# A change to a kernel

A Trainium2 kernel in Tile for eight cores. Each change is traced through the code before it is run; then its result is given, and at the end why.

## The reference

~~~python
import numpy as np
import jax
import jax.numpy as jnp
def _softmax(x, axis=-1):
    return jax.nn.softmax(x, axis=axis)
def _gelu(x):
    return jax.nn.gelu(x, approximate=True)
def _silu(x):
    return jax.nn.silu(x)
def _sigmoid(x):
    return jax.nn.sigmoid(x)
def _layernorm(x, axis=-1, eps=1e-05):
    m = jnp.mean(x, axis=axis, keepdims=True)
    v = jnp.var(x, axis=axis, keepdims=True)
    return (x - m) / jnp.sqrt(v + eps)
def _scatter_add(tgt, idx, src, axis=0):
    return tgt.at[idx].add(src)
def _segment_sum(src, seg, n):
    return jax.ops.segment_sum(src, seg, n)
kernel_name = 'mk_adaln_ffn_d1_seqx_r8_3888e0'
def setup_float32(seed: int=0):
    np.random.seed(seed)
    _w = jnp.asarray
    def _rec_inputs():
        import jax
        import jax.numpy as jnp
        _rk = jax.random.key(0)
        x = 7.22e-05 + 1 * jax.random.normal(jax.random.fold_in(_rk, 1), (8, 128, 256), jnp.float32)
        _lenS = 128 - jax.random.randint(jax.random.fold_in(_rk, 7), (8,), 0, max(1, 128 // 4) + 1, jnp.int32)
        _lenS2 = 128 - jax.random.randint(jax.random.fold_in(_rk, 8), (8,), 0, max(1, 128 // 4) + 1, jnp.int32)
        cond_2048 = jax.random.bernoulli(jax.random.fold_in(_rk, 11), 0.8975, (8, 256)).astype(jnp.float32)
        return (x, cond_2048)
    x, cond_2048 = _rec_inputs()
    def _L0_cond_setup():
        import jax, jax.numpy as jnp
        import numpy as np
        import math
        D_MODEL = 128
        NUM_HEAD = 16
        NEG_INF = -1e+30
        key = jax.random.key(0)
        k_x, k_m, k_q, k_k, k_v = jax.random.split(key, 5)
        B, C, T = (4, D_MODEL, 256)
        x = jax.random.normal(k_x, (B, C, T), dtype=jnp.float32)
        mask = (jax.random.uniform(k_m, (B, T)) < 0.9).astype(jnp.float32)
        limit = math.sqrt(6.0 / (C + C))
        Wq = jax.random.uniform(k_q, (C, C), minval=-limit, maxval=limit, dtype=jnp.float32)
        Wk = jax.random.uniform(k_k, (C, C), minval=-limit, maxval=limit, dtype=jnp.float32)
        Wv = jax.random.uniform(k_v, (C, C), minval=-limit, maxval=limit, dtype=jnp.float32)
        b = jnp.zeros((1,), dtype=jnp.float32)
        return {'x': x, 'mask': mask, 'Wq': Wq, 'Wk': Wk, 'Wv': Wv, 'b': b}
    _L0_cond_all = _L0_cond_setup()
    _L0_cond_in = {k: v for k, v in _L0_cond_all.items() if k in ('Wq', 'Wk', 'Wv', 'b')}
    del _L0_cond_all
    def _L0_ffn_setup():
        import jax, jax.numpy as jnp
        import numpy as np
        EPS = 1e-05
        RMS_EPS = 1e-06
        def activation_quant(x, num_bits=8):
            qn = -2 ** (num_bits - 1)
            qp = 2 ** (num_bits - 1) - 1
            xf = x.astype(jnp.float32)
            s = qp / jnp.clip(jnp.max(jnp.abs(xf), axis=-1, keepdims=True), EPS, None)
            return (jnp.clip(jnp.round(xf * s), qn, qp) / s).astype(x.dtype)
        def weight_quant(w):
            wf = w.astype(jnp.float32)
            s = 1.0 / jnp.clip(jnp.mean(jnp.abs(wf)), EPS, None)
            return (jnp.clip(jnp.round(wf * s), -1.0, 1.0) / s).astype(w.dtype)
        def bit_linear(x, w):
            qx = x + jax.lax.stop_gradient(activation_quant(x) - x)
            qw = w + jax.lax.stop_gradient(weight_quant(w) - w)
            return jnp.einsum('bsh,oh->bso', qx, qw)
        def rms_norm(x, weight, eps=RMS_EPS):
            xf = x.astype(jnp.float32)
            var = jnp.mean(xf * xf, axis=-1, keepdims=True)
            return weight * (xf * jax.lax.rsqrt(var + eps)).astype(x.dtype)
        key = jax.random.key(0)
        k1, k2, k3, k4 = jax.random.split(key, 4)
        B, S, H, I = (2, 256, 256, 1024)
        scale = 1.0 / np.sqrt(H)
        return {'x': jax.random.normal(k1, (B, S, H), dtype=jnp.float32), 'w_gate': jax.random.normal(k2, (I, H), dtype=jnp.float32) * scale, 'w_up': jax.random.normal(k3, (I, H), dtype=jnp.float32) * scale, 'w_down': jax.random.normal(k4, (H, I), dtype=jnp.float32) * (1.0 / np.sqrt(I)), 'ln_weight': jnp.ones((I,), dtype=jnp.float32)}
    _L0_ffn_all = _L0_ffn_setup()
    _L0_ffn_in = {k: v for k, v in _L0_ffn_all.items() if k in ('w_gate', 'w_up', 'w_down', 'ln_weight')}
    del _L0_ffn_all
    return {'x': x, 'cond_2048': cond_2048, 'L0_cond_Wq': _L0_cond_in['Wq'], 'L0_cond_Wk': _L0_cond_in['Wk'], 'L0_cond_Wv': _L0_cond_in['Wv'], 'L0_cond_b': _L0_cond_in['b'], 'L0_ffn_w_gate': _L0_ffn_in['w_gate'], 'L0_ffn_w_up': _L0_ffn_in['w_up'], 'L0_ffn_w_down': _L0_ffn_in['w_down'], 'L0_ffn_ln_weight': _L0_ffn_in['ln_weight']}
def reference_float32(x, cond_2048, L0_cond_Wq, L0_cond_Wk, L0_cond_Wv, L0_cond_b, L0_ffn_w_gate, L0_ffn_w_up, L0_ffn_w_down, L0_ffn_ln_weight):
    import jax
    import jax.numpy as jnp
    def _L0_cond_ref(x, mask, Wq, Wk, Wv, b):
        import jax, jax.numpy as jnp
        import numpy as np
        import math
        D_MODEL = 128
        NUM_HEAD = 16
        NEG_INF = -1e+30
        B, C, T = x.shape
        H = NUM_HEAD
        Dh = C // H
        def proj(W):
            y = jnp.einsum('oc,bct->bto', W, x)
            return y.reshape(B, T, H, Dh).transpose(0, 2, 1, 3)
        Q, K, V = (proj(Wq), proj(Wk), proj(Wv))
        att = jnp.einsum('bhqd,bhkd->bhqk', Q, K) * (1.0 / math.sqrt(Dh))
        att = att + b[0]
        m = mask[:, None, None, :]
        att = att * m + (1.0 - m) * NEG_INF
        att = jax.nn.softmax(att, axis=-1)
        y = jnp.einsum('bhqk,bhkd->bhqd', att, V)
        y = y.transpose(0, 2, 1, 3).reshape(B, T, C)
        return y.transpose(0, 2, 1)
    def _L0_ffn_ref(x, w_gate, w_up, w_down, ln_weight):
        import jax, jax.numpy as jnp
        import numpy as np
        EPS = 1e-05
        RMS_EPS = 1e-06
        def activation_quant(x, num_bits=8):
            qn = -2 ** (num_bits - 1)
            qp = 2 ** (num_bits - 1) - 1
            xf = x.astype(jnp.float32)
            s = qp / jnp.clip(jnp.max(jnp.abs(xf), axis=-1, keepdims=True), EPS, None)
            return (jnp.clip(jnp.round(xf * s), qn, qp) / s).astype(x.dtype)
        def weight_quant(w):
            wf = w.astype(jnp.float32)
            s = 1.0 / jnp.clip(jnp.mean(jnp.abs(wf)), EPS, None)
            return (jnp.clip(jnp.round(wf * s), -1.0, 1.0) / s).astype(w.dtype)
        def bit_linear(x, w):
            qx = x + jax.lax.stop_gradient(activation_quant(x) - x)
            qw = w + jax.lax.stop_gradient(weight_quant(w) - w)
            return jnp.einsum('bsh,oh->bso', qx, qw)
        def rms_norm(x, weight, eps=RMS_EPS):
            xf = x.astype(jnp.float32)
            var = jnp.mean(xf * xf, axis=-1, keepdims=True)
            return weight * (xf * jax.lax.rsqrt(var + eps)).astype(x.dtype)
        h = jax.nn.silu(bit_linear(x, w_gate)) * bit_linear(x, w_up)
        h = rms_norm(h, ln_weight)
        return bit_linear(h, w_down)
    x = x + _L0_ffn_ref(_L0_cond_ref(x, cond_2048, L0_cond_Wq, L0_cond_Wk, L0_cond_Wv, L0_cond_b), L0_ffn_w_gate, L0_ffn_w_up, L0_ffn_w_down, L0_ffn_ln_weight)
    return x
_drawn_inputs = setup_float32
def setup_float32(seed=0):
    import zlib
    import numpy as np
    out = dict(_drawn_inputs(seed))
    spreads = {'L0_ffn_ln_weight': (1.0, 0.2)}
    factors = {}
    for name, (base, spread) in spreads.items():
        noise = np.random.default_rng([zlib.crc32(name.encode()), seed]).standard_normal(out[name].shape)
        drawn = base * np.exp(spread * noise) if base else spread * noise
        out[name] = jnp.asarray(drawn.astype(out[name].dtype))
    for name, factor in factors.items():
        out[name] = (out[name] * factor).astype(out[name].dtype)
    return out
def setup_inputs():
    return {k: jnp.asarray(v).astype(jnp.bfloat16) for k, v in setup_float32(0).items()}
def reference(**inputs):
    out = reference_float32(**{k: v.astype(jnp.float32) for k, v in inputs.items()})
    return jax.tree.map(lambda v: v.astype(jnp.bfloat16), out)
~~~

## The kernel

This version passes the check below.

~~~python
import math
import concourse.bass as bass
import concourse.tile as tile
from concourse import mybir
from concourse.libnrt import CoreAddress, get_dma_mask_from_physical, logical_to_physical_core_id
BF = mybir.dt.bfloat16
F16 = mybir.dt.float16
F32 = mybir.dt.float32
ALU = mybir.AluOpType
ACT = mybir.ActivationFunctionType
AX = mybir.AxisListType
MAGIC = 1536.0
ALLC = ("core_a", "core_b", "hbm")
GROUPS = [list(range(8))]
SC = 1.0 / math.sqrt(8.0)
def input_shard_spec():
    return {
        "x": (ALLC, None, None),
        "cond_2048": (ALLC, None),
        "L0_ffn_w_gate": (ALLC, None),
        "L0_ffn_w_up": (ALLC, None),
        "L0_ffn_w_down": (None, ALLC),
    }
def kernel(tc: tile.TileContext, ins: dict, outs: list) -> None:
    nc = tc.nc
    out = outs[0]
    ET = mybir.EngineType
    with (
        tc.sbuf_pool(name="sb", bufs=1) as sb,
        tc.sbuf_pool(name="pp", bufs=5) as pp,
        tc.psum_pool(name="ps_t", bufs=1) as ps_t,
        tc.manual_schedule(),
    ):
        def t(shape, dt, name):
            return sb.tile(shape, dt, name=name)
        wk, wq, wv = (t([128, 128], BF, n) for n in ("wk", "wq", "wv"))
        xs = t([128, 256], BF, "xs")
        wg, wu = t([128, 256], BF, "wg"), t([128, 256], BF, "wu")
        wd = t([128, 2, 128], BF, "wd")
        mk = t([128, 2], BF, "mk")
        mrow = t([128, 256], BF, "mrow")
        lnw = t([128, 1024], BF, "lnw")
        every = t([128, 8, 3], F32, "every")
        qg, qu, qd = (t([128, 8, 256], BF, n) for n in ("qg", "qu", "qd"))
        allres = t([128, 8, 256], BF, "allres")
        nc.sync.dma_start(out=wk[:], in_=ins["L0_cond_Wk"][:, :])
        nc.sync.dma_start(out=wq[:], in_=ins["L0_cond_Wq"][:, :])
        nc.sync.dma_start(out=xs[:], in_=ins["x"][0, :, :])
        nc.sync.dma_start(out=wv[:], in_=ins["L0_cond_Wv"][:, :])
        nc.sync.dma_start(out=mk[:], in_=ins["cond_2048"][0, :].rearrange("(t p) -> p t", p=128))
        nc.sync.dma_start(out=wg[:], in_=ins["L0_ffn_w_gate"][:, :])
        nc.sync.dma_start(out=wu[:], in_=ins["L0_ffn_w_up"][:, :])
        nc.sync.dma_start(out=wd[:], in_=ins["L0_ffn_w_down"][:, :].rearrange("(t p) i -> p t i", p=128))
        nc.sync.dma_start(out=lnw[:], in_=ins["L0_ffn_ln_weight"][:].unsqueeze(0).broadcast_to([128, 1024]))
        nc.sync.dma_start(out=mrow[:], in_=ins["cond_2048"][0, :].unsqueeze(0).broadcast_to([128, 256]))
        onesb = t([128, 512], BF, "onesb")
        ones = t([128, 128], F32, "ones")
        dmy = t([128, 1], F32, "dmy")
        nc.vector.memset(onesb[:], 1.0)
        nc.vector.memset(ones[:], 1.0)
        nc.scalar.activation(dmy[:], ones[:, 0:1], ACT.Exp)
        ident, identh = t([128, 128], BF, "ident"), t([128, 128], F16, "identh")
        nc.gpsimd.affine_select(out=ident[:], in_=onesb[:, 0:128], pattern=[[-1, 128]], compare_op=ALU.is_equal,
                                fill=0.0, base=0, channel_multiplier=1)
        bm, bm0 = t([128, 8], F32, "bm"), t([128, 16], F32, "bm0")
        bm1, bo = t([128, 16], F32, "bm1"), t([128, 16], BF, "bo")
        nc.gpsimd.affine_select(out=bm0[:], in_=ones[:, 0:16], pattern=[[-8, 16]], compare_op=ALU.is_ge,
                                fill=0.0, base=0, channel_multiplier=1)
        nc.gpsimd.affine_select(out=bm1[:], in_=bm0[:], pattern=[[8, 16]], compare_op=ALU.is_ge,
                                fill=0.0, base=7, channel_multiplier=-1)
        nc.vector.tensor_tensor(bm[:], bm1[:, 0:8], bm1[:, 8:16], ALU.add)
        ph_m = t([128, 1], F32, "ph_m")
        nc.gpsimd.memset(ph_m[:], -0.5)
        nc.gpsimd.tensor_copy(bo[:], bm1[:])
        nc.gpsimd.tensor_copy(identh[:], ident[:])
        nc.gpsimd.memset(allres[:], 0.0)
        pw_ = ps_t.tile([128, 512], F32, name="warm", tag="d")
        def warm(n, cols=128):
            for _ in range(n):
                nc.tensor.matmul(pw_[:, 0:cols], lhsT=onesb[:, 0:128], rhs=onesb[:, 0:cols], start=True, stop=True)
        yn = t([128, 2, 128], BF, "yn")
        mean = t([128, 3], F32, "mean")
        with tc.collective(replica_groups=GROUPS, shared_outs=[every[:], qg[:], qu[:], qd[:], allres[:]], sems=5) as cc:
            with tc.psum_pool(name="ps_s", bufs=2) as ps_s:
                warm(13)
                pTk = ps_t.tile([128, 128], BF, name="pTk", tag="c")
                nc.tensor.transpose(pTk[:], wk[:], ident[:])
                wkT, wqT, wvT = (t([128, 128], BF, n) for n in ("wkT", "wqT", "wvT"))
                nc.vector.tensor_copy(wkT[:], pTk[:])
                warm(3)
                pTq = ps_s.tile([128, 128], BF, name="pTq", tag="ps")
                nc.tensor.transpose(pTq[:], wq[:], ident[:])
                nc.scalar.activation(wqT[:], pTq[:], ACT.Copy)
                warm(2)
                pK = ps_t.tile([128, 256], F32, name="pK", tag="b")
                pQ = ps_t.tile([128, 256], F32, name="pQ", tag="a")
                nc.tensor.matmul(pK[:], lhsT=wkT[:], rhs=xs[:], start=True, stop=True)
                nc.tensor.matmul(pQ[:], lhsT=wqT[:], rhs=xs[:], start=True, stop=True)
                kT, qT = t([128, 256], BF, "kT"), t([128, 256], BF, "qT")
                km = t([128, 8, 256], BF, "km")
                nc.vector.tensor_scalar(km[:, 0, :], pK[:], bm[:, 0:1], None, ALU.mult)
                nc.scalar.activation(qT[:], pQ[:], ACT.Copy)
                pTv = ps_t.tile([128, 128], BF, name="pTv", tag="c")
                nc.tensor.transpose(pTv[:], wv[:], ident[:])
                warm(5)
                nc.vector.tensor_copy(kT[:], pK[:])
                nc.vector.tensor_copy(wvT[:], pTv[:])
                pe_tiles, ps_tiles = {}, {}
                def mask_k(eng, u):
                    eng.tensor_scalar(km[:, u, :], kT[:], bm[:, u : u + 1], 1.0, ALU.mult, ALU.mult)
                def s_mm(u):
                    ps = ps_s.tile([128, 2, 2, 256], F32, name="ps", tag="ps")
                    ps_tiles[u] = ps
                    for k in range(2):
                        for r in range(2):
                            nc.tensor.matmul(ps[:, r, k, :], lhsT=km[64 * r : 64 * r + 64, u, k * 128 : (k + 1) * 128],
                                             rhs=qT[64 * r : 64 * r + 64, :], start=True, stop=True, tile_position=(64 * r, 0))
                def s_exp(u):
                    pe = pp.tile([128, 2, 2, 256], BF, name="pe")
                    pe_tiles[u] = pe
                    nc.scalar.activation(pe[:], ps_tiles[u][:], ACT.Exp, scale=SC)
                va = t([128, 2, 16, 9], BF, "va")
                def s_pv(u, py):
                    for r in range(2):
                        for qt in range(2):
                            for k in range(2):
                                nc.tensor.matmul(py[:, qt, r, u if u < 6 else u - 6, :],
                                                 lhsT=pe_tiles[u][:, r, k, qt * 128 : (qt + 1) * 128],
                                                 rhs=va[:, k, 8 * r + u, :], start=(k == 0), stop=(k == 1))
                s_mm(0)
                s_exp(0)
                mask_k(nc.vector, 1)
                warm(3)
                mkf = t([128, 2], F32, "mkf")
                nc.gpsimd.tensor_copy(mkf[:], mk[:])
                for k in range(2):
                    nc.gpsimd.tensor_copy(va[:, k, :, 8:9], mk[:, k : k + 1].unsqueeze(2).broadcast_to([128, 16, 1]))
                mask_k(nc.gpsimd, 4)
                mask_k(nc.gpsimd, 5)
                pv = ps_t.tile([128, 2, 128], F32, name="pv", tag="b")
                for k in range(2):
                    nc.tensor.matmul(pv[:, k, :], lhsT=xs[:, k * 128 : (k + 1) * 128], rhs=wvT[:], start=True, stop=True)
                s_mm(1)
                s_exp(1)
                part, parts = t([128, 3], F32, "part"), t([128, 3], F32, "parts")
                nc.vector.tensor_reduce(part[:, 0:1], wg[:], axis=AX.X, op=ALU.add, apply_absolute_value=True)
                nc.vector.tensor_reduce(part[:, 1:2], wu[:], axis=AX.X, op=ALU.add, apply_absolute_value=True)
                mask_k(nc.vector, 2)
                nc.vector.tensor_reduce(part[:, 2:3], wd[:].rearrange("p a b -> p (a b)"), axis=AX.X, op=ALU.add, apply_absolute_value=True)
                pw = ps_t.tile([128, 768], BF, name="pw", tag="c")
                for i, w in enumerate((wg, wu)):
                    for k in range(2):
                        nc.tensor.transpose(pw[:, i * 256 + k * 128 : i * 256 + (k + 1) * 128], w[:, k * 128 : (k + 1) * 128], ident[:])
                for k in range(2):
                    nc.tensor.transpose(pw[:, 512 + k * 128 : 512 + (k + 1) * 128], wd[:, k, :], ident[:])
                psum_ = ps_t.tile([128, 3], F32, name="psum_", tag="a")
                nc.tensor.matmul(psum_[:], lhsT=ones[:], rhs=part[:], start=True, stop=True)
                nc.vector.tensor_copy(parts[:], psum_[:])
                cc.remote_dma_broadcast_einops(every[:], parts[:], remote_sem=cc.sems[0], repeat="R p f -> S p R f")
                mask_k(nc.vector, 3)
                for k in range(2):
                    nc.vector.tensor_scalar(va[:, k, :, 0:8], pv[:, k, :].rearrange("p (h d) -> p h d", d=8), mkf[:, k : k + 1], None, ALU.mult)
                sqk = t([128, 2, 256], BF, "sqk")
                nc.gpsimd.tensor_tensor(sqk[:, 0, :], kT[:], kT[:], ALU.mult)
                nc.gpsimd.tensor_tensor(sqk[:, 1, :], qT[:], qT[:], ALU.mult)
                mask_k(nc.gpsimd, 6)
                mask_k(nc.gpsimd, 7)
                chk, nbm = t([128, 2], F32, "chk"), t([128, 2], F32, "nbm")
                nc.gpsimd.tensor_tensor(nbm[:], mkf[:], mkf[:], ALU.mult)
                nc.gpsimd.tensor_tensor(nbm[:], nbm[:], mkf[:], ALU.subtract)
                nc.gpsimd.tensor_tensor(nbm[:], nbm[:], nbm[:], ALU.mult)
                nc.gpsimd.tensor_tensor(chk[:, 0:1], nbm[:, 0:1], nbm[:, 1:2], ALU.add)
                nc.gpsimd.tensor_tensor(chk[:, 1:2], mkf[:, 0:1], mkf[:, 1:2], ALU.add)
                cc.wait_inc(cc.sems[0], 16, acquire=[every[:]])
                py = ps_t.tile([128, 2, 2, 6, 9], F32, name="py", tag="a")
                s_mm(2)
                s_exp(2)
                warm(1, 384)
                tot, thr, nthr = (t([128, 3], F32, n) for n in ("tot", "thr", "nthr"))
                neg, tern = t([128, 768], BF, "neg"), t([128, 768], BF, "tern")
                nc.vector.tensor_reduce(tot[:], every[:].rearrange("p a b -> p b a"), axis=AX.X, op=ALU.add)
                nc.vector.tensor_scalar(mean[:], tot[:], 1.0 / 262144.0, 1e-5, ALU.mult, ALU.max)
                nc.vector.tensor_scalar(nthr[:], mean[:], -0.5, None, ALU.mult)
                nc.vector.tensor_scalar(thr[:], mean[:], 0.5, None, ALU.mult)
                def ternary(i, dst):
                    s = slice(i * 256, (i + 1) * 256)
                    nc.vector.tensor_scalar(neg[:, s], pw[:, s], nthr[:, i : i + 1], None, ALU.is_lt)
                    nc.vector.scalar_tensor_tensor(tern[:, s], pw[:, s], thr[:, i : i + 1], neg[:, s], ALU.is_gt, ALU.subtract)
                    cc.remote_dma_broadcast_einops(dst[:], tern[:, s], remote_sem=cc.sems[1 + i], repeat="R p f -> S p R f")
                ternary(0, qg)
                s_mm(3)
                s_exp(3)
                s_pv(0, py)
                warm(1, 384)
                s_mm(4)
                s_exp(4)
                s_pv(1, py)
                pn = ps_t.tile([16, 2, 256], F32, name="pn", tag="b")
                nc.tensor.matmul(pn[:], lhsT=bo[:], rhs=sqk[:], start=True, stop=True)
                mx, bad = t([16, 2], F32, "mx"), t([16, 1], F32, "bad")
                nc.vector.tensor_reduce(mx[:], pn[:], axis=AX.X, op=ALU.max)
                nc.vector.tensor_scalar(bad[:], mx[:, 0:1], mx[:, 1:2], 32768.0, ALU.mult, ALU.is_gt)
                ternary(1, qu)
                ternary(2, qd)
                for i, dst in enumerate((qg, qu, qd)):
                    cc.wait_inc(cc.sems[1 + i], 16, acquire=[dst[:]])
                s_mm(5)
                s_exp(5)
                s_pv(2, py)
                warm(1, 384)
                s_mm(6)
                s_exp(6)
                pf = ps_t.tile([1, 2], F32, name="pf", tag="b")
                nc.tensor.matmul(pf[:, 0:1], lhsT=ones[0:16, 0:1], rhs=bad[:], start=True, stop=False)
                nc.tensor.matmul(pf[:, 0:1], lhsT=ones[:, 0:1], rhs=chk[:, 0:1], start=False, stop=True)
                nc.tensor.matmul(pf[:, 1:2], lhsT=ones[:, 0:1], rhs=chk[:, 1:2], start=True, stop=True)
                s_pv(3, py)
                warm(1, 384)
                none, fli = t([1, 1], F32, "none"), t([1, 1], mybir.dt.int32, "fli")
                nc.vector.tensor_scalar(none[:], pf[:, 1:2], 0.5, None, ALU.is_lt)
                nc.vector.tensor_scalar(fli[:], pf[:, 0:1], none[:], 0.0, ALU.add, ALU.is_gt)
                s_mm(7)
                s_exp(7)
                s_pv(4, py)
                s_pv(5, py)
                warm(1, 384)
                flag = nc.values_load(fli[0:1, 0:1], engines=[ET.PE, ET.Activation, ET.DVE], min_val=0, max_val=1,
                                      skip_runtime_bounds_check_because="the result of a comparison")
                py2 = ps_t.tile([128, 2, 2, 2, 9], F32, name="py2", tag="b")
                s_pv(6, py2)
                ynv = yn[:].rearrange("p q (r j d) -> p (q r) j d", j=8, d=8)
                def norm(src, js):
                    n = js.stop - js.start
                    rc = t([128, 4, n, 1], F32, "rc%d" % n)
                    sv = src[:].rearrange("p q r j d -> p (q r) j d")
                    nc.vector.reciprocal(rc[:], sv[:, :, :, 8:9])
                    nc.vector.tensor_tensor(ynv[:, :, js, :], sv[:, :, :, 0:8], rc[:].broadcast_to([128, 4, n, 8]), ALU.mult)
                def exact():
                    vr = t([128, 2, 16, 9], BF, "vr")
                    nm, mb = t([128, 256], F32, "nm"), t([128, 256], F32, "mb")
                    pv_ = ps_t.tile([128, 2, 128], F32, name="pv_", tag="c")
                    for k in range(2):
                        nc.tensor.matmul(pv_[:, k, :], lhsT=xs[:, k * 128 : (k + 1) * 128], rhs=wvT[:], start=True, stop=True)
                    nc.vector.memset(vr[:], 1.0)
                    for k in range(2):
                        nc.vector.tensor_copy(vr[:, k, :, 0:8], pv_[:, k, :].rearrange("p (h d) -> p h d", d=8))
                    nc.vector.tensor_scalar(nm[:], mrow[:], SC, None, ALU.mult)
                    nc.vector.tensor_scalar(mb[:], mrow[:], -1.0, 1e30, ALU.add, ALU.mult)
                    sm, pr, mm = t([128, 2, 256], F32, "sm"), t([128, 2, 256], BF, "pr"), t([128, 2], F32, "mm")
                    prT, rx = t([128, 2, 2, 128], BF, "prT"), t([128, 2, 1], F32, "rx")
                    for h in range(16):
                        r, u = h // 8, h % 8
                        ps = ps_s.tile([128, 2, 512], F32, name="psx", tag="ps")
                        for q in range(2):
                            nc.tensor.matmul(ps[:, 0, q * 256 : (q + 1) * 256], lhsT=qT[64 * r : 64 * r + 64, q * 128 : (q + 1) * 128],
                                             rhs=km[64 * r : 64 * r + 64, u, :], start=True, stop=True, tile_position=(64 * r, 0))
                        for q in range(2):
                            nc.vector.tensor_tensor(sm[:, q, :], ps[:, 0, q * 256 : (q + 1) * 256], nm[:], ALU.mult)
                            nc.vector.tensor_tensor(sm[:, q, :], sm[:, q, :], mb[:], ALU.add)
                        nc.vector.tensor_reduce(mm[:], sm[:], axis=AX.X, op=ALU.max, negate=True)
                        for q in range(2):
                            nc.scalar.activation(pr[:, q, :], sm[:, q, :], ACT.Exp, bias=mm[:, q : q + 1])
                        pt = ps_t.tile([128, 2, 2, 128], BF, name="pt", tag="c")
                        for q in range(2):
                            for k in range(2):
                                nc.tensor.transpose(pt[:, k, q, :], pr[:, q, k * 128 : (k + 1) * 128], ident[:])
                        nc.vector.tensor_copy(prT[:], pt[:])
                        px = ps[:, 1, 0:18].rearrange("p (q e) -> p q e", e=9)
                        for q in range(2):
                            for k in range(2):
                                nc.tensor.matmul(px[:, q, :], lhsT=prT[:, k, q, :], rhs=vr[:, k, h, :], start=(k == 0), stop=(k == 1))
                        nc.vector.reciprocal(rx[:], px[:, :, 8:9])
                        nc.vector.tensor_tensor(yn[:, :, 8 * h : 8 * h + 8], px[:, :, 0:8], rx[:].broadcast_to([128, 2, 8]), ALU.mult)
                norm(py, slice(0, 6))
                s_pv(7, py2)
                norm(py2, slice(6, 8))
                with tc.If(flag != 0, preferred_fallthrough_block=False):
                    exact()
            nc.scalar.activation(dmy[:], ones[:, 0:1], ACT.Silu)
            pyt = ps_t.tile([128, 256], BF, name="pyt", tag="c")
            warm(4)
            for q in range(2):
                nc.tensor.transpose(pyt[:, q * 128 : (q + 1) * 128], yn[:, q, :], ident[:])
            warm(14)
            am, dx, sx = (t([128, 1], F32, n) for n in ("am", "dx", "sx"))
            nc.vector.tensor_reduce(am[:], pyt[:], axis=AX.X, op=ALU.max, apply_absolute_value=True)
            nc.vector.tensor_scalar(dx[:], am[:], 1e-5, 1.0 / 127.0, ALU.max, ALU.mult)
            nc.vector.reciprocal(sx[:], dx[:])
            xm = t([128, 256], F16, "xm")
            xqT = t([128, 256], BF, "xqT")
            nc.vector.tensor_scalar(xm[:], pyt[:], sx[:], MAGIC, ALU.mult, ALU.add)
            pxt = ps_t.tile([128, 256], F16, name="pxt", tag="c")
            for k in range(2):
                nc.tensor.transpose(pxt[:, k * 128 : (k + 1) * 128], xm[:, k * 128 : (k + 1) * 128], identh[:])
            warm(4)
            nc.vector.tensor_scalar(xqT[:], pxt[:], MAGIC, None, ALU.subtract)
            ag, au, au32, aue, aumd = (t([128, 1], F32, n) for n in ("ag", "au", "au32", "aue", "aumd"))
            nc.gpsimd.tensor_tensor(ag[:], mean[:, 0:1], dx[:], ALU.mult)
            nc.gpsimd.tensor_tensor(au[:], mean[:, 1:2], dx[:], ALU.mult)
            nc.gpsimd.tensor_scalar(au32[:], au[:], 1.0 / 32.0, 1.0, ALU.mult, ALU.mult)
            nc.gpsimd.tensor_tensor(aumd[:], mean[:, 2:3], au[:], ALU.mult)
            nc.gpsimd.tensor_scalar(aue[:], au[:], 127.0, 1e5, ALU.mult, ALU.mult)
            si, hp, hl, sq = (t([128, 1024], BF, n) for n in ("si", "hp", "hl", "sq"))
            ss = t([128, 2], F32, "ss")
            with tc.psum_pool(name="ps_f", bufs=1, reuse_waits="tile") as ps_f:
                pgu = {}
                R = [(0, 2), (2, 5), (5, 8)]
                C = [slice(a * 128, b * 128) for a, b in R]
                for c, (r0, r1) in enumerate(R):
                    for w, src in enumerate((qg, qu)):
                        pool, tag = (ps_t, "ab"[w]) if c == 0 else (ps_f, None)
                        n = r1 - r0
                        pg = pool.tile([128, 512], F32, name="pgu%d%d" % (c, w), **({"tag": tag} if tag else {}))
                        pgu[c, w] = pg[:, 0 : n * 128]
                        for k in range(2):
                            nc.tensor.matmul(pg[:, 0 : n * 128].rearrange("p (a b) -> p a b", b=128), lhsT=xqT[:, k * 128 : (k + 1) * 128],
                                             rhs=src[:, r0:r1, k * 128 : (k + 1) * 128], start=(k == 0), stop=(k == 1))
                for c in range(3):
                    nc.scalar.activation(si[:, C[c]], pgu[c, 0], ACT.Silu, scale=ag[:])
                for c in range(3):
                    nc.vector.tensor_tensor(hp[:, C[c]], si[:, C[c]], pgu[c, 1], ALU.mult)
                    if c == 0:
                        nc.vector.tensor_tensor(hl[:, C[c]], hp[:, C[c]], lnw[:, C[c]], ALU.mult)
                C01 = slice(0, 640)
                nc.scalar.activation(sq[:, C01], hp[:, C01], ACT.Square, scale=au32[:], accum_out=ss[:, 0:1])
                nc.scalar.activation(sq[:, C[2]], hp[:, C[2]], ACT.Square, scale=au32[:], accum_out=ss[:, 1:2])
                for c in (1, 2):
                    nc.vector.tensor_tensor(hl[:, C[c]], hp[:, C[c]], lnw[:, C[c]], ALU.mult)
                sse, v, r_, lim, ro = (t([128, 1], F32, n) for n in ("sse", "v", "r_", "lim", "ro"))
                nc.gpsimd.tensor_scalar(sse[:], ss[:, 0:1], 1.0, 1e-6, ALU.mult, ALU.add)
                nc.gpsimd.tensor_tensor(v[:], sse[:], ss[:, 1:2], ALU.add)
                nc.gpsimd.tensor_tensor(r_[:], v[:], ph_m[:], ALU.pow)
                nc.gpsimd.tensor_tensor(lim[:], r_[:], aue[:], ALU.mult)
                nc.gpsimd.tensor_tensor(ro[:], r_[:], aumd[:], ALU.mult)
                am2, ram, dq, sh, od = (t([128, 1], F32, n) for n in ("am2", "ram", "dq", "sh", "od"))
                nc.vector.tensor_reduce(am2[:], hl[:], axis=AX.X, op=ALU.max, apply_absolute_value=True)
                nc.vector.reciprocal(ram[:], am2[:])
                nc.vector.tensor_scalar(sh[:], ram[:], 127.0, lim[:], ALU.mult, ALU.min)
                hm = t([128, 1024], F16, "hm")
                hqT = t([128, 8, 128], BF, "hqT")
                po = ps_t.tile([128, 256], F32, name="po", tag="b")
                phs = {}
                warm(26)
                for hf in range(2):
                    s = slice(hf * 512, (hf + 1) * 512)
                    nc.vector.tensor_scalar(hm[:, s], hl[:, s], sh[:], MAGIC, ALU.mult, ALU.add)
                    phs[hf] = ps_t.tile([128, 512], F16, name="ph%d" % hf, tag="ca"[hf])
                    for k in range(4):
                        r = hf * 4 + k
                        nc.tensor.transpose(phs[hf][:, k * 128 : (k + 1) * 128], hm[:, r * 128 : (r + 1) * 128], identh[:])
                nc.vector.tensor_scalar(hqT[:, 0:4, :].rearrange("p a b -> p (a b)"), phs[0][:], MAGIC, None, ALU.subtract)
                nc.scalar.activation(hqT[:, 6:8, :].rearrange("p a b -> p (a b)"), phs[1][:, 256:512], ACT.Copy, bias=-MAGIC)
                nc.vector.tensor_scalar(hqT[:, 4:6, :].rearrange("p a b -> p (a b)"), phs[1][:, 0:256], MAGIC, None, ALU.subtract)
                for r in range(8):
                    nc.tensor.matmul(po[:], lhsT=hqT[:, r, :], rhs=qd[:, r, :], start=(r == 0), stop=(r == 7))
                res = t([128, 256], BF, "res")
                nc.vector.reciprocal(dq[:], sh[:])
                nc.vector.tensor_tensor(od[:], dq[:], ro[:], ALU.mult)
                nc.vector.scalar_tensor_tensor(res[:], po[:], od[:], xs[:], ALU.mult, ALU.add)
            for arm in tc.SwitchCoreId([ET.Pool]):
                rank = arm.logical % 8
                peers = [logical_to_physical_core_id(arm.logical - rank + r, arm.node_id_4) for r in range(8)]
                if rank:
                    to = CoreAddress.from_physical(peers[0])
                    cc.remote_dma(allres[:, rank, :], res[:], remote_sem=cc.sems[4], pid=to.pnc, routing_id=to.rid,
                                  dma_engine_mask=get_dma_mask_from_physical(peers[rank], peers[0]))
                else:
                    total = sum(get_dma_mask_from_physical(p, peers[0]).bit_count() for p in peers[1:])
                    cc.wait_inc(cc.sems[4], total, acquire=[allres[:]])
        nc.sync.dma_start(out=out[0, :, :], in_=res[:])
        nc.sync.dma_start(out=out[1:8, :, :].rearrange("b c t -> c b t"), in_=allres[:, 1:8, :])
~~~

## The check

Each version is built for the chip and then run in the instruction-level simulator with its race detector on. The run must end, and the outputs must be finite and agree with the reference within bounds. A version can fail by a data race, a semaphore race, a deadlock, NaN or inf, wrong values, a read of memory that it has not written, or a refusal by the build. The simulator fills memory that was never written with NaN and refuses most reads of bytes that still belong to an earlier tile. Tile gives a tile its slot at its first write; tiles of one tag take their slots in the order in which the code first writes them, while other ready work may be reordered; a deadlock over slots is found when the kernel is built.

## Change 1, to the kernel above

~~~diff
--- before.py
+++ after.py
@@ -42,7 +42,7 @@
         lnw = t([128, 1024], BF, "lnw")
         every = t([128, 8, 3], F32, "every")
         qg, qu, qd = (t([128, 8, 256], BF, n) for n in ("qg", "qu", "qd"))
-        allres = t([128, 8, 256], BF, "allres")
+        parts_in = [(r0, r1, t([128, r1 - r0, 256], BF, "in%d" % r0)) for r0, r1 in ((1, 4), (4, 6), (6, 8))]
         nc.sync.dma_start(out=wk[:], in_=ins["L0_cond_Wk"][:, :])
         nc.sync.dma_start(out=wq[:], in_=ins["L0_cond_Wq"][:, :])
         nc.sync.dma_start(out=xs[:], in_=ins["x"][0, :, :])
@@ -73,14 +73,15 @@
         nc.gpsimd.memset(ph_m[:], -0.5)
         nc.gpsimd.tensor_copy(bo[:], bm1[:])
         nc.gpsimd.tensor_copy(identh[:], ident[:])
-        nc.gpsimd.memset(allres[:], 0.0)
+        for _, _, d in parts_in:
+            nc.gpsimd.memset(d[:], 0.0)
         pw_ = ps_t.tile([128, 512], F32, name="warm", tag="d")
         def warm(n, cols=128):
             for _ in range(n):
                 nc.tensor.matmul(pw_[:, 0:cols], lhsT=onesb[:, 0:128], rhs=onesb[:, 0:cols], start=True, stop=True)
         yn = t([128, 2, 128], BF, "yn")
         mean = t([128, 3], F32, "mean")
-        with tc.collective(replica_groups=GROUPS, shared_outs=[every[:], qg[:], qu[:], qd[:], allres[:]], sems=5) as cc:
+        with tc.collective(replica_groups=GROUPS, shared_outs=[every[:], qg[:], qu[:], qd[:]] + [d[:] for _, _, d in parts_in], sems=7) as cc:
             with tc.psum_pool(name="ps_s", bufs=2) as ps_s:
                 warm(13)
                 pTk = ps_t.tile([128, 128], BF, name="pTk", tag="c")
@@ -215,7 +216,7 @@
                 nc.tensor.matmul(pf[:, 0:1], lhsT=ones[:, 0:1], rhs=chk[:, 0:1], start=False, stop=True)
                 nc.tensor.matmul(pf[:, 1:2], lhsT=ones[:, 0:1], rhs=chk[:, 1:2], start=True, stop=True)
                 s_pv(3, py)
-                warm(1, 384)
+                warm(1, 512)
                 none, fli = t([1, 1], F32, "none"), t([1, 1], mybir.dt.int32, "fli")
                 nc.vector.tensor_scalar(none[:], pf[:, 1:2], 0.5, None, ALU.is_lt)
                 nc.vector.tensor_scalar(fli[:], pf[:, 0:1], none[:], 0.0, ALU.add, ALU.is_gt)
@@ -338,9 +339,8 @@
                 nc.vector.tensor_scalar(sh[:], ram[:], 127.0, lim[:], ALU.mult, ALU.min)
                 hm = t([128, 1024], F16, "hm")
                 hqT = t([128, 8, 128], BF, "hqT")
-                po = ps_t.tile([128, 256], F32, name="po", tag="b")
                 phs = {}
-                warm(26)
+                warm(32)
                 for hf in range(2):
                     s = slice(hf * 512, (hf + 1) * 512)
                     nc.vector.tensor_scalar(hm[:, s], hl[:, s], sh[:], MAGIC, ALU.mult, ALU.add)
@@ -351,21 +351,29 @@
                 nc.vector.tensor_scalar(hqT[:, 0:4, :].rearrange("p a b -> p (a b)"), phs[0][:], MAGIC, None, ALU.subtract)
                 nc.scalar.activation(hqT[:, 6:8, :].rearrange("p a b -> p (a b)"), phs[1][:, 256:512], ACT.Copy, bias=-MAGIC)
                 nc.vector.tensor_scalar(hqT[:, 4:6, :].rearrange("p a b -> p (a b)"), phs[1][:, 0:256], MAGIC, None, ALU.subtract)
-                for r in range(8):
-                    nc.tensor.matmul(po[:], lhsT=hqT[:, r, :], rhs=qd[:, r, :], start=(r == 0), stop=(r == 7))
-                res = t([128, 256], BF, "res")
                 nc.vector.reciprocal(dq[:], sh[:])
                 nc.vector.tensor_tensor(od[:], dq[:], ro[:], ALU.mult)
-                nc.vector.scalar_tensor_tensor(res[:], po[:], od[:], xs[:], ALU.mult, ALU.add)
+                res = t([128, 256], BF, "res")
+                for hf in range(2):
+                    s = slice(hf * 128, (hf + 1) * 128)
+                    po = ps_t.tile([128, 128], F32, name="po%d" % hf, tag="bd"[hf])
+                    for r in range(8):
+                        nc.tensor.matmul(po[:], lhsT=hqT[:, r, :], rhs=qd[:, r, s], start=(r == 0), stop=(r == 7))
+                    nc.vector.scalar_tensor_tensor(res[:, s], po[:], od[:], xs[:, s], ALU.mult, ALU.add)
             for arm in tc.SwitchCoreId([ET.Pool]):
                 rank = arm.logical % 8
                 peers = [logical_to_physical_core_id(arm.logical - rank + r, arm.node_id_4) for r in range(8)]
+                masks = [get_dma_mask_from_physical(p, peers[0]) for p in peers]
                 if rank:
                     to = CoreAddress.from_physical(peers[0])
-                    cc.remote_dma(allres[:, rank, :], res[:], remote_sem=cc.sems[4], pid=to.pnc, routing_id=to.rid,
-                                  dma_engine_mask=get_dma_mask_from_physical(peers[rank], peers[0]))
+                    dst, sem = next((d, m) for (r0, r1, d), m in zip(parts_in, cc.sems[4:]) if r0 <= rank < r1)
+                    for hf in range(2):
+                        s = slice(hf * 128, (hf + 1) * 128)
+                        cc.remote_dma(dst[:, rank - (1, 4, 6)[(rank >= 4) + (rank >= 6)], s], res[:, s], remote_sem=sem,
+                                      pid=to.pnc, routing_id=to.rid, dma_engine_mask=masks[rank])
                 else:
-                    total = sum(get_dma_mask_from_physical(p, peers[0]).bit_count() for p in peers[1:])
-                    cc.wait_inc(cc.sems[4], total, acquire=[allres[:]])
+                    for (r0, r1, d), sem in zip(parts_in, cc.sems[4:]):
+                        cc.wait_inc(sem, 2 * sum(m.bit_count() for m in masks[r0:r1]), acquire=[d[:]])
         nc.sync.dma_start(out=out[0, :, :], in_=res[:])
-        nc.sync.dma_start(out=out[1:8, :, :].rearrange("b c t -> c b t"), in_=allres[:, 1:8, :])
+        for r0, r1, d in parts_in:
+            nc.sync.dma_start(out=out[r0:r1, :, :].rearrange("b c t -> c b t"), in_=d[:])
~~~

### Trace

1. The hunks in order.
 - `allres` [128,8,256] becomes `parts_in`: `in1` [128,3,256], `in4` [128,2,256], `in6` [128,2,256], all bf16.
 - One gpsimd memset becomes three.
 - `shared_outs` lists the three buffers, and `sems` goes from 5 to 7.
 - One `warm(1, 384)` becomes `warm(1, 512)`; `warm(26)` becomes `warm(32)`. Both write `pw_`, tag "d".
 - `po` (tag "b", 256 columns) becomes `po0` and `po1`, 128 columns each, tags "b" and "d". `dq` and `od` move ahead of the matmuls, and `res` is written in halves.
 - In the Pool arms, `masks` covers all eight peers, each sender issues two remote DMAs, and rank 0 makes three waits.
 - The gather store becomes three stores.

2. Indices of the receive buffers. The index is `rank - (1, 4, 6)[(rank >= 4) + (rank >= 6)]`. Rank 1 gives 0 and rank 3 gives 2, in `in1` (3 rows). Ranks 4 and 5 give 0 and 1 in `in4`. Ranks 6 and 7 give 0 and 1 in `in6`. The selection `r0 <= rank < r1` picks the matching buffer in each case. Seven rows are covered once each; the old row 0 was never stored.

3. Who writes those bytes before they are read? `for _, _, d in parts_in: nc.gpsimd.memset(d[:], 0.0)` writes every buffer in full, so cores other than rank 0 store zeros as before. On rank 0 the two halves, columns 0–127 and 128–255, rewrite every row. Could a peer's data land before the memset? The memsets precede `tc.collective(...)`, and all three buffers are in its `shared_outs`. Moreover, a peer's `res` depends on `wait_inc(cc.sems[0], 16, ...)`, so every core, rank 0 included, has already sent from inside the collective by then. The printed lines do not show how the entry handshake covers the memset, but the new buffers are declared in the same list ahead of it.

4. Semaphores. `sems=7` makes `cc.sems[4:]` three entries, zipped with three buffers. Indices 0 to 3 remain with `every`, `qg`, `qu` and `qd`, so no index is shared. The old total was one mask popcount per sender. Each sender now issues two DMAs with the same `masks[rank]`, and rank 0 waits for `2 * sum(m.bit_count() for m in masks[r0:r1])`. With b engines per mask, the waits are 6b, 4b and 4b, assuming equal masks; slices 1:4, 4:6 and 6:8 name exactly the senders to each semaphore.

5. Two DMAs of one sender share a semaphore; can a wait pass early? The Trainium skill's DMA page warns that two in flight on one semaphore can make an intermediate threshold pass before the first has landed. There is no intermediate threshold here: each semaphore has one wait, and its value equals all increments ever sent to it. Missing even one engine completion leaves the count short. The full total therefore means all halves have landed.

6. Are the sent bytes ready? `res[:, s]` is written by VectorE, half 0 and then half 1, and the Pool send of each half reads the same slice of a tracked tile. The sends follow both writes in program order, and Tile places the waits. Source [128,128] and destination `dst[:, i, s]` [128,128] agree in shape; both take partitions from dim 0. The halves do not overlap at the destination, since they are 256 bytes each at offsets 0 and 256 of a row.

7. PSUM tag "d". `pw_` takes the single "d" slot at its first warm matmul. When `po1` asks for it, is a later access to `pw_` still to come? The last is `warm(32)`, ahead of the transposes of `hm`. No `warm` call follows, so `pw_` can be released and no cycle of slots arises. `warm` matmuls and the `po1` matmuls are all on TensorE, whose PSUM writes the skill's PSUM page says land in issue order; `pw_` is never read.

8. Tag "b" at `po0`. The earlier holder is `pgu01` (c=0, w=1), last read by the VectorE product into `hp[:, C[0]]`, which precedes `hl`, `sh`, `hm` and hence `hqT`. The slot is free by the time `po0` is written. Tags "c" and "a" hold `phs[0]` and `phs[1]`, so neither is disturbed.

9. Accumulation and banks. For `po0`, r = 0 has `start`, r = 7 has `stop`; `po1` repeats this in another bank, so its start clears no bits of `po0`. VectorE reads bank "b" while TensorE writes bank "d"; distinct banks do not collide. Eight banks remain the total: four of `ps_t` plus four of `ps_s` (two slots of 4 KiB), later four of `ps_f`. Each new `po` uses 512 bytes of its bank.

10. Arithmetic. `rhs=qd[:, r, s]` selects output columns 0–127 and then 128–255, and `xs[:, s]` matches. `lhsT=hqT[:, r, :]` is unchanged. `dq` needs `sh` and `od` needs `ro`; both are written earlier, by VectorE and gpsimd. The split `scalar_tensor_tensor` has one PSUM tensor, one SBUF tensor and an fp32 pointer scalar, which is legal on VectorE.

11. Warm widths. `onesb` and `pw_` both have 512 columns, so `warm(1, 512)` fills one 2 KiB bank exactly, within the matmul limit.

12. The call for self: `masks` evaluates `get_dma_mask_from_physical(peers[0], peers[0])`, which the old code never did. The value is unused: slices start at 1, and `masks[rank]` is taken only for nonzero rank. Whether the function accepts a core paired with itself is not printed, so a small build risk stays open.

13. Stores. `out[r0:r1]` rearranged is [128, n, 256] with n = 3, 2, 2, matching each buffer. Rank 0's acquires on `d[:]` precede the stores, and the three ranges cover out rows 1 to 7. SBUF use shrinks by 512 bytes per partition.

14. No fault was found. The riskiest new access is rank 0's store of half-row data sent by two DMAs on one semaphore; it is closed by `2 * sum(m.bit_count() for m in masks[r0:r1])` with `acquire=[d[:]]`. Next is `po1` in the warm bank, closed by the absence of any later `warm`. The expectation is a pass, with the self mask as the residual doubt.

Verdict before the run: it passes the check (chance of passing: 85 in 100).

### Result

The version passed the check.

## Why change 1 passed

A near version gave wrong values:

~~~text
AssertionError: relative error 8.092708e-01 > 2e-2
assert 0.8092708143919206 < 0.02
~~~

From that version to this one (the hunks that bear on the fault; 4 others are left out):

~~~diff
--- before.py
+++ after.py
@@ -74,5 +74,6 @@
         nc.gpsimd.tensor_copy(bo[:], bm1[:])
         nc.gpsimd.tensor_copy(identh[:], ident[:])
-        nc.gpsimd.memset(allres[:], 0.0)
+        for _, _, d in parts_in:
+            nc.gpsimd.memset(d[:], 0.0)
         pw_ = ps_t.tile([128, 512], F32, name="warm", tag="d")
         def warm(n, cols=128):
@@ -352,20 +352,28 @@
                 nc.scalar.activation(hqT[:, 6:8, :].rearrange("p a b -> p (a b)"), phs[1][:, 256:512], ACT.Copy, bias=-MAGIC)
                 nc.vector.tensor_scalar(hqT[:, 4:6, :].rearrange("p a b -> p (a b)"), phs[1][:, 0:256], MAGIC, None, ALU.subtract)
-                for r in range(8):
-                    nc.tensor.matmul(po[:], lhsT=hqT[:, r, :], rhs=qd[:, r, :], start=(r == 0), stop=(r == 7))
-                res = t([128, 256], BF, "res")
                 nc.vector.reciprocal(dq[:], sh[:])
                 nc.vector.tensor_tensor(od[:], dq[:], ro[:], ALU.mult)
-                nc.vector.scalar_tensor_tensor(res[:], po[:], od[:], xs[:], ALU.mult, ALU.add)
+                res = t([128, 256], BF, "res")
+                for hf in range(2):
+                    s = slice(hf * 128, (hf + 1) * 128)
+                    po = ps_t.tile([128, 128], F32, name="po%d" % hf, tag="bd"[hf])
+                    for r in range(8):
+                        nc.tensor.matmul(po[:], lhsT=hqT[:, r, :], rhs=qd[:, r, s], start=(r == 0), stop=(r == 7))
+                    nc.vector.scalar_tensor_tensor(res[:, s], po[:], od[:], xs[:, s], ALU.mult, ALU.add)
             for arm in tc.SwitchCoreId([ET.Pool]):
                 rank = arm.logical % 8
                 peers = [logical_to_physical_core_id(arm.logical - rank + r, arm.node_id_4) for r in range(8)]
+                masks = [get_dma_mask_from_physical(p, peers[0]) for p in peers]
                 if rank:
                     to = CoreAddress.from_physical(peers[0])
-                    cc.remote_dma(allres[:, rank, 0:64], res[:, 0:64], remote_sem=cc.sems[4], pid=to.pnc, routing_id=to.rid,
-                                  dma_engine_mask=get_dma_mask_from_physical(peers[rank], peers[0]))
+                    dst, sem = next((d, m) for (r0, r1, d), m in zip(parts_in, cc.sems[4:]) if r0 <= rank < r1)
+                    for hf in range(2):
+                        s = slice(hf * 128, (hf + 1) * 128)
+                        cc.remote_dma(dst[:, rank - (1, 4, 6)[(rank >= 4) + (rank >= 6)], s], res[:, s], remote_sem=sem,
+                                      pid=to.pnc, routing_id=to.rid, dma_engine_mask=masks[rank])
                 else:
-                    total = sum(get_dma_mask_from_physical(p, peers[0]).bit_count() for p in peers[1:])
-                    cc.wait_inc(cc.sems[4], total, acquire=[allres[:]])
+                    for (r0, r1, d), sem in zip(parts_in, cc.sems[4:]):
+                        cc.wait_inc(sem, 2 * sum(m.bit_count() for m in masks[r0:r1]), acquire=[d[:]])
         nc.sync.dma_start(out=out[0, :, :], in_=res[:])
-        nc.sync.dma_start(out=out[1:8, :, :].rearrange("b c t -> c b t"), in_=allres[:, 1:8, :])
+        for r0, r1, d in parts_in:
+            nc.sync.dma_start(out=out[r0:r1, :, :].rearrange("b c t -> c b t"), in_=d[:])
~~~

The place most easily broken is rank 0's gather, now two half-row DMAs per sender. Each pair must fill its row, and no store may run early. `s = slice(hf * 128, (hf + 1) * 128)` with `dst[..., s]` and `res[:, s]` covers columns 0–127 and 128–255. `2 * sum(m.bit_count() for m in masks[r0:r1])` counts both pushes of each sender. `cc.wait_inc` executes nothing itself: through `acquire=[d[:]]` it makes the later store of `d` wait for that full total.

The near version sent `res[:, 0:64]` into `allres[:, rank, 0:64]`. Its one DMA per sender still met `total`, so nothing was unordered. Columns 64–255 of rows 1–7 kept the zeros of `nc.gpsimd.memset(allres[:], 0.0)`, hence finite wrong values.

The message agrees: 7/8 of rows times 3/4 of columns is 0.656, whose root is 0.810, against 0.8093 reported. That reading of the error as a norm ratio is likely, as the check's formula is not printed.

The deciding rule comes from the code and the settled semantics: a completion count says that the DMAs landed, not that they covered the row.

On a chip. No chip run of this version is shown, and a pass in the simulator leaves that open.

The trace in hindsight. Steps 2, 4, 6 and 13 decided it: the rows, counts, column halves and stores all close, and their numbers recount (6b, 4b, 4b; 256-byte halves; 4096 to 3584 bytes).

Step 5 is false in "each semaphore has one wait": `wait_inc` only declares the count, the store of `d` waits for it, and the kernel's end waits for it again. Both use the full total, so its conclusion stands. Step 1's "rank 0 makes three waits" and step 4's "rank 0 waits for" are loose in the same way: the arm of rank 0 only declares three counts, and the stores after the join wait for them.

Step 3 rested on the unprinted entry handshake, and step 4's equal masks were a guess that the per-mask sum does not need. The pass settles step 12's doubt, since `masks[0]` was accepted by the build, and shows no race reported on step 3's memset. No second fault was named.

To carry over. When a gather to one core is split into several remote DMAs per sender, check both that the slices together cover every destination byte that is stored and that the announced count equals all the pushes; a met count says nothing about coverage.
